# A change to a kernel

A Trainium2 kernel in raw Bass. Each change is traced through the code before it is run; then its result is given, and at the end why.

## The inputs

The reference program's inputs, by name, type and shape:

~~~text
x: float32 [6250, 256]
src: int32 [100000]
dst: int32 [100000]
L0_gnn_W_self: float32 [256, 256]
L0_gnn_W_neigh: float32 [256, 256]
L0_gnn_b: float32 [256]
L0_ffn_gamma: float32 [256]
L0_ffn_beta: float32 [256]
L0_ffn_Wr: float32 [256, 8]
L0_ffn_br: float32 [8]
L0_ffn_W1: float32 [8, 256, 512]
L0_ffn_b1: float32 [8, 512]
L0_ffn_W2: float32 [8, 512, 256]
L0_ffn_b2: float32 [8, 256]
~~~

## The kernel

This version passes the check below. Parts that the changes do not touch are left out, as marked.

~~~python
import math
from contextlib import ExitStack
import concourse.bass as bass
from concourse import mybir
P = 128
F32 = mybir.dt.float32
I32 = mybir.dt.int32
U32 = mybir.dt.uint32
ALU = mybir.AluOpType
ACT = mybir.ActivationFunctionType
AX = mybir.AxisListType
EPS = 1e-5
GT = 4
GS = 4
# ... lines 15 to 17 left out
AHEAD = 5
XF = 3
XP = 6
XR = 9
XW = 3
XY = 6
CONSTS = 16
EMPTY = 18
SHARE = 17 * P
# ... lines 27 to 29 left out
DENSE_BLOCKS = (0, 3, 6, 9, 18, 47)
DENSE_GAP = (1.25, 2.3)
MERGE_CLAIMS = ((28, 12), (32, 16), (36, 20), (40, 24), (44, 28))
# ... lines 33 to 38 stand in the diff
FIRST_LIST = 8
LIST_STEP = 4
FINISH_GAP = (3.45, 3.18)
TILE_GAP = 1.75
BLOCK_STEPS = {"turn": (0, 0), "copy": (1, 0), "product": (2, 1), "x1": (3, 1), "root": (3, 1), "normal": (4, 2),
# ... lines 44 to 46 left out
TILE_STEPS = {"turn": (0, 0), "copy": (1, 0), "hidden": (2, 1), "bias": (3, 1), "gelu": (3, 1), "result": (4, 2),
              "weigh": (5, 2), "store": (7, 4), "add": (9, 5)}
DENSE_STEPS = {"hidden": (0, 0), "bias": (1, 0), "gelu": (1, 0), "result": (2, 1), "sum": (3, 1)}
def plan(NB, NG, NE):
# ... lines 51 to 55 left out
    late = NB - 5
# ... lines 57 to 66 left out
        for step, at in BLOCK_STEPS.items():
# ... lines 68 to 74 left out
    at = 0.0
# ... lines 76 to 79 left out
    at = 0.0
# ... lines 81 to 92 left out
    dense_at = {step: [] for step in DENSE_STEPS}
    tile_at = {step: [] for step in TILE_STEPS}
    slot = 0
    for at, is_tile, i in sorted(runs):
        slot = max(slot + 1, math.ceil(at))
# ... lines 98 to 104 left out
    tile_at["add"] = [max(tile_at["add"][:j + 1]) for j in range(len(tight))]
    merges = []
    at = 0
    claimed = [(lists[[n for n, _ in lists].index(n)][1], upto) for n, upto in MERGE_CLAIMS]
    for tiles, upto in (*claimed, (lists[-1][1] - NE, LAST_CLAIM), (lists[-1][1], NB - 3)):
        at = max(at, tile_at["add"][tiles - 1] + 4)
# ... lines 111 to 115 left out
def build(nc, x, src, dst, w_self, w_neigh, b_gnn, gamma, beta, w_r, b_r, w1, b1, w2, b2, out):
    NP, D = x.shape
    NB = NP // P
    NT = src.shape[1]
    NG = NT // GT
# ... lines 121 to 127 stand in the diff
    first_of = [sum(CHUNKS[:c]) for c in range(len(CHUNKS) + 1)]
    LC_N = len(CHUNKS)
    assert CAP >= NP + P and NE * SHARE % (2 * P) == 0
    assert first_of[-1] == NB and NG % GS == 0 and NJ_ALL <= P and DK == 2 and NE == 8
    done_at, block_at, dense_at, lists, tile_at, list_of, order, merges = plan(NB, NG, NE)
    NJ = len(list_of)
# ... lines 134 to 140 stand in the diff
    rank = [n - sum(d < n for d in DENSE_BLOCKS) for n in range(NB)]
    for d, n in enumerate(DENSE_BLOCKS):
        assert n + 2 >= NB or dense_at["sum"][NE * d] < block_at["choose"][n + 2]
        assert d < 1 or dense_at["hidden"][NE * d - 1] <= block_at["copy_normal"][n]
    for step, of_tile in (("hidden", "hidden"), ("bias", "bias"), ("gelu", "gelu"), ("result", "result"), ("sum", "weigh")):
        slots_of = [tile_at[of_tile][i] if is_tile else dense_at[step][i] for is_tile, i in order]
        assert all(slots_of[i] < slots_of[i + 1] or order[i][0] and order[i + 1][0] and slots_of[i] == slots_of[i + 1]
                   for i in range(UNITS - 1))
# ... lines 149 to 155 stand in the diff
    unchecked = {"skip_runtime_bounds_check_because": "worked out on the chip from node numbers, within these bounds"}
    with ExitStack() as ctx:
        def sb(name, shape, dt=F32):
            return ctx.enter_context(nc.sbuf_tensor(name, shape, dt))
        def sem(name):
            return ctx.enter_context(nc.semaphore(name))
        bank = [ctx.enter_context(nc.psum_tensor(f"bank{i}", [P, 512], F32)) for i in range(8)]
        turned_b, hidden_b, result_b, sums_b, product_b, small_b = bank[2:8]
# ... lines 164 to 171 left out
        agg = sb("agg", [P, NB + 1, D + 1])
        ring = sb("ring", [P, GS * GT, D + 1])
        onehot = sb("onehot", [P, GS, GT, P])
        onehot_flat = onehot[:, :, :, :].rearrange("p a b c -> p (a b c)")
# ... lines 176 to 183 left out
        b2_sb = sb("b2_sb", [P, NE, D])
# ... lines 185 to 187 left out
        iota = sb("iota", [P, P])
        iota_p = sb("iota_p", [P, 1])
# ... lines 190 to 198 left out
        empty_row = sb("empty_row", [P, R])
        src_sb = sb("src_sb", [P, NT], I32)
        dst_i = sb("dst_i", [P, NT], I32)
# ... lines 202 to 208 stand in the diff
        in_second = sb("in_second", [P, NG])
        n_missed = sb("n_missed", [P, 2])
        missed_i = sb("missed_i", [1, 1], I32)
# ... lines 212 to 219 left out
        rows = [sb(f"rows{s}", [P, 2, R]) for s in range(XP)]
# ... lines 221 to 234 left out
        places = sb("places", [P, NE])
# ... lines 236 to 247 left out
        reach = sb("reach", [1, NJ_ALL, NE])
        list_f = sb("list_f", [1, 2, NJ_ALL])
        list_i = sb("list_i", [1, NJ_ALL, 2], I32)
        end_i = sb("end_i", [1, NE], I32)
# ... lines 252 to 271 stand in the diff
        var_ready, root_ready, stats_ready, feat_ready = (sem(n) for n in ("var_ready", "root_ready", "stats_ready", "feat_ready"))
        table_out = sem("table_out")
        trash_out = sem("trash_out")
        base_ready, base_bc, miss_sum, miss_bc, miss_ready = (
            sem(n) for n in ("base_ready", "base_bc", "miss_sum", "miss_bc", "miss_ready"))
        chain = sem("chain")
        gathered = [sem(f"gathered{q}") for q in range(GS)]
        hot_ready, summed, added = (sem(n) for n in ("hot_ready", "summed", "added"))
# ... lines 280 to 282 left out
        class Pass:
# ... lines 284 to 331 left out
            def unit(self, j):
                return unit_of_tile[j] if self.planned else j
            def slot(self, n, depth):
                return n % depth if self.planned else 0
            def use(self, n, depth):
                return n // depth + 1 if self.planned else n + 1
            def freed(self, n, depth):
                return max(n - depth + 1, 0) if self.planned else n
        main, again = Pass("p", True), Pass("r", False)
# ... lines 341 to 353 stand in the diff
        def blocks_in(t, step, ahead=0):
            return [n for n in range(NB) if block_at[step][n] - ahead == t]
        def routed_in(t, step):
            return [n for n in blocks_in(t, step) if n < LAST and n not in DENSE_BLOCKS]
        def tiles_in(t, step, ahead=0):
            return [j for j in range(NJ) if tile_at[step][j] - ahead == t]
        def early_in(t, step, ahead=0):
            return [u for u in range(EARLY) if dense_at[step][u] - ahead == t]
        def merges_in(t, ahead=0):
            return [i for i in range(STAGE_MERGES) if merges[i][2] - ahead == t]
        def merges_beside(e):
            return range(STAGE_MERGES + sum(MERGES_BESIDE[:e]), min(STAGE_MERGES + sum(MERGES_BESIDE[:e + 1]), len(merges)))
        def tiles_put(hold, S, count):
            if S.planned:
                for k in range(2):
                    hold(S.y_put[k], 16 * ((count + 1 - k) // 2))
            else:
                hold(S.y_put[0], 16 * count)
        def x1_of(S, n):
            return agg[:, NB - 1 - n, 0:D] if S.planned else agg[:, bass.ds(n, 1), 0:D].rearrange("p o d -> p (o d)")
        def slots_at(S, n):
            return slots_of[:, NB - 1 - n, :] if S.planned else slot_1[:, :]
# ... lines 376 to 379 left out
        def _(sp):
            def hold(s, v):
                if isinstance(v, int) and v == 0:
                    return
                sp.wait_ge(s, v)
                if not isinstance(v, int):
                    sp.sem_inc(gate_sp, 1)
# ... lines 387 to 400 left out
            sp.dma_start(bg_sb[:, :], b_gnn.broadcast_to([P, D])).then_inc(small_in, 16)
            sp.dma_start(wr_sb[:, :, :], w_r.rearrange("(k p) n -> p k n", p=P)).then_inc(small_in, 16)
            sp.dma_start(br_sb[:, :], b_r.broadcast_to([P, NE])).then_inc(small_in, 16)
            sp.dma_start(gb_sb[:, 0, :], gamma).then_inc(small_in, 16)
            sp.dma_start(gb_sb[:, 1, :], beta).then_inc(small_in, 16)
            def load_nodes(S, n, b):
                s = S.slot(n, XF)
# ... lines 408 to 416 stand in the diff
                    for m in range(max(rank[n] - XP + 1, 0), rank[n] + 1):
                        sp.wait_ge(S.scattered[m % XP], 32 * (m // XP + 1))
                else:
                    sp.wait_ge(S.scattered[0], 32 * (n + 1))
            def close_lists(S, n_lists):
                sp.wait_ge(S.listed, n_lists)
                for e0 in range(0, NE, 4):
                    ends = load_values(mybir.EngineType.SP, end_i[0:1, e0:e0 + 4], NE * CAP - P, **unchecked)
                    for end in ends:
                        sp.dma_start(rows_tab[bass.ds(end, P), :], empty_row[:, :]).then_inc(S.ends_out, 16)
# ... lines 427 to 434 left out
            def load_rows(S, j):
                s = S.slot(j, XR)
                hold(S.y_set, S.freed(j, XR))
                at, = load_values(mybir.EngineType.SP, list_i[0:1, bass.ds(j, 1), 1], NE * CAP + (EMPTY - 1) * P, **unchecked)
                sp.dma_start(row[s][:, :], rows_tab[bass.ds(at, P), :]).then_inc(S.row_in[s], 16)
            def load_w1_of(S, j):
# ... lines 441 to 443 left out
                sp.dma_start(w1_of[w], w1[bass.ds(e, 1), :, :].rearrange("o (k p) h -> p (o k) h", p=P)).then_inc(S.w1_in[w], 16)
            def store_rows(S, j):
                if S.planned:
                    tiles_put(hold, S, max(j - 1, 0))
# ... lines 448 to 453 stand in the diff
                sp.dma_start(expert_out[bass.ds(at, P), :], y_out[S.slot(j, XY)][:, :]).then_inc(S.y_put[S.slot(j, 2)], 16)
            load_nodes(main, 0, NB - 1)
            seen = -1
            for t in range(END):
                if t in range(1, 2 * HK, 2):
                    k = t // 2
                    sp.wait_ge(summed, t)
                    sp.dma_start(w2_sb[:, k, :, :], w2[:, k * P:(k + 1) * P, :].rearrange("e p d -> p e d")).then_inc(w2_in, 16)
                if t == 2 * HK + 1:
                    sp.wait_ge(summed, t)
                    sp.dma_start(b1_sb[:, :, :], b1).then_inc(w2_in, 16)
                    sp.dma_start(b2_sb[:, :, :], b2.broadcast_to([P, NE * D]).rearrange("p (e d) -> p e d", e=NE)).then_inc(w2_in, 16)
                if 2 * HK + 2 <= t < 2 * HK + 2 + EMPTY:
                    i = t - (2 * HK + 2)
                    sp.dma_start(rows_tab[NE * SHARE + i * P:NE * SHARE + (i + 1) * P, :], empty_row[:, :]).then_inc(trash_out, 16)
# ... lines 469 to 479 stand in the diff
                for u in early_in(t, "hidden", 2):
                    load_early_w1(u)
                for u in early_in(t, "sum", -1):
# ... lines 483 to 497 left out
            if DENSE_BLOCKS[-1] == LAST - 1:
                sp.wait_ge(added, NG)
                store_dense(len(DENSE_BLOCKS) - 1)
            for i in range(STAGE_MERGES, len(merges)):
                store_merged(i)
            sp.wait_ge(d_sum, 2 * (EARLY + NE))
# ... lines 504 to 510 stand in the diff
                sp.dma_start(dst_i[:, :], dst).then_inc(dst_in, 16)
                sp.wait_ge(edges_done, 1)
                for i in range(EMPTY):
                    sp.dma_start(rows_tab[NE * CAP + i * P:NE * CAP + (i + 1) * P, :], empty_row[:, :]).then_inc(trash_out, 16)
# ... lines 515 to 519 left out
                sp.wait_ge(trash_out, 16 * (FILLS + 2 * EMPTY + 1))
# ... lines 521 to 523 left out
                with sp.Fori(1, NJ_ALL) as j:
                    load_rows(again, j)
# ... lines 526 to 532 stand in the diff
                with sp.Fori(1, NB) as n:
                    merge_again(n)
        @block.gpsimd
        def _(pool):
            def hold(s, v):
                if isinstance(v, int) and v == 0:
                    return
                pool.wait_ge(s, v)
                if not isinstance(v, int):
                    pool.sem_inc(gate_pool, 1)
# ... lines 543 to 566 left out
            def gather(t):
# ... lines 568 to 572 left out
                for i in range(GT):
                    k = g * GT + i
                    pool.indirect_dma_start(group_row(t, i)[:, 0:D], None, x if t < RAW else table,
                                            bass.IndirectOffsetOnAxis(src_sb[:, k:k + 1], 0)).then_inc(gathered[q], 16)
            def scatter_rows(S, n):
# ... lines 578 to 580 left out
                for c in range(2):
                    pool.indirect_dma_start(rows_tab, bass.IndirectOffsetOnAxis(slots_at(S, n)[:, c:c + 1], 0),
                                            rows[s][:, c, :], None).then_inc(S.scattered[s], 16)
# ... lines 584 to 598 stand in the diff
                gather(t)
            pool.wait_ge(table_out, 16 * LC_N)
            for t in range(END):
                if RAW <= t < NG:
# ... lines 603 to 610 stand in the diff
            n_miss = pool.value_load(missed_i[0:1, 0:1], min_val=0, max_val=2 * NT * P)
            with pool.If(n_miss > 0):
                pool.wait_ge(dst_in, 32)
                pool.memset(ring[:, 0, D:D + 1], 1.0).then_inc(ring_ones, 1)
                with pool.Fori(0, NT) as t:
                    pool.wait_ge(m_sum, NB * t + 1)
                    pool.tensor_copy(idx[:, 0:1], src_sb[:, bass.ds(t, 1)]).then_inc(m_idx, 1)
                    pool.wait_ge(m_idx, t + 1)
                    pool.sem_inc(gate_pool, 1)
                    pool.indirect_dma_start(ring[:, 0, 0:D], None, table,
                                            bass.IndirectOffsetOnAxis(idx[:, 0:1], 0)).then_inc(m_gathered, 16)
# ... lines 622 to 625 left out
                def take_again(n):
                    hold(edges_done, n * 16 + 1)
# ... lines 628 to 634 stand in the diff
                    take_again(n)
        @block.scalar
        def _(act):
            def hold(s, v):
                if isinstance(v, int) and v == 0:
                    return
                act.wait_ge(s, v)
                if not isinstance(v, int):
                    act.sem_inc(gate_act, 1)
            act.dma_start(dst_i[:, :], dst).then_inc(dst_in, 16)
            x_v = x.rearrange("(p b) d -> p b d", p=P)
            for c in range(1, LC_N, 2):
                s = slice(first_of[c], first_of[c + 1])
                act.dma_start(xs[:, s, :], x_v[:, s, :]).then_inc(x_in[c], 16)
# ... lines 649 to 655 stand in the diff
                act.activation(rstd[:, lo:hi], mv[:, lo:hi, 1], ACT.Sqrt, bias=eps_1[:, 0:1]).then_inc(root_ready, 1)
            def raw_root_of(t):
                lo, hi = t * GT, (t + 1) * GT
                act.wait_ge(var_ready, LC_N + t + 1)
                act.activation(rstd[:, lo:hi], mv[:, lo:hi, 1], ACT.Sqrt, bias=eps_1[:, 0:1]).then_inc(root_ready, 1)
            def raw_normal(t):
                act.wait_ge(stats_ready, LC_N + t + 1)
                for i in range(t * GT, (t + 1) * GT):
                    r = group_row(t, i - t * GT)[:, 0:D]
                    last = act.activation(r, r, ACT.Identity, bias=nmr[:, i:i + 1], scale=rstd[:, i:i + 1])
# ... lines 666 to 669 left out
            for c in range(LC_N):
                lo, hi = first_of[c], first_of[c + 1]
# ... lines 672 to 751 left out
                for j in tiles_in(t, "copy"):
# ... lines 753 to 790 left out
        def _(pe):
            def hold(s, v):
                if isinstance(v, int) and v == 0:
                    return
                pe.wait_ge(s, v)
                if not isinstance(v, int):
                    pe.sem_inc(gate_pe, 1)
# ... lines 798 to 876 left out
            def hidden(S, u, turned):
# ... lines 878 to 880 left out
                for c in range(HK):
                    for k in range(DK):
                        last = pe.matmul(hidden_b[:, c * P:(c + 1) * P], w1_of[w][:, k, c * P:(c + 1) * P],
# ... lines 884 to 888 left out
            def result_free(i):
                if i:
                    is_tile, k = order[i - 1]
                    if is_tile:
                        pe.wait_ge(main.c_y, k + 1)
                    else:
                        pe.wait_ge(d_sum, 2 * (k + 1))
            def results(S, j):
                s = S.slot(S.unit(j), 2)
# ... lines 898 to 903 stand in the diff
                for k in range(HK):
                    last = pe.matmul(result_b[:, 0:D], hid[s][:, k, :],
                                     w2_sb[:, k, bass.ds(e, 1), :].rearrange("p o d -> p (o d)"), start=(k == 0), stop=(k == HK - 1))
                last.then_inc(S.result, 1)
# ... lines 908 to 917 stand in the diff
                if e == 0:
                    pe.wait_ge(main.normal_copied, NB)
# ... lines 920 to 923 left out
                for c in range(HK):
                    for k in range(DK):
                        last = pe.matmul(dense_hidden_b[e % 2][:, c * P:(c + 1) * P], w1_of[w][:, k, c * P:(c + 1) * P],
                                         normal_t[LAST % 2][:, k, :], start=(k == 0), stop=(k == DK - 1))
                last.then_inc(d_hidden, 1)
            def dense_result(e):
# ... lines 930 to 934 left out
                for k in range(HK):
                    last = pe.matmul(dense_result_b[e % 2][:, 0:D], hid[e % 2][:, k, :], w2_sb[:, k, e, :],
                                     start=(k == 0), stop=(k == HK - 1))
                last.then_inc(d_result, 1)
            for t in range(END):
                for n in blocks_in(t, "turn"):
                    turn_sums(main, n, NB - 1 - n)
                for j in tiles_in(t, "turn"):
                    turn_row(main, j)
                for u in early_in(t, "hidden"):
                    if u % NE == 0:
                        pe.wait_ge(main.normal_copied, DENSE_BLOCKS[u // NE] + 1)
# ... lines 947 to 960 left out
                for n in blocks_in(t, "turn_normal"):
# ... lines 962 to 967 stand in the diff
                    early_result(u)
                for j in tiles_in(t, "result"):
# ... lines 970 to 974 left out
                if t == CLAIMS:
                    pe.wait_ge(miss_sum, 1)
                    pe.matmul(small_b[0:1, 0:1], n_missed[:, 0:1], ones[:, 0:1], start=True, stop=True).then_inc(miss_bc, 1)
# ... lines 978 to 1009 left out
        def _(dve):
            def hold(s, v):
                if isinstance(v, int) and v == 0:
                    return
                dve.wait_ge(s, v)
                if not isinstance(v, int):
                    dve.sem_inc(gate_dve, 1)
            links = [0]
            def link(ins):
                links[0] += 1
                ins.then_inc(chain, 1)
                dve.wait_ge(chain, links[0])
            def linker(s, first, count):
                done = [0]
                def after(ins):
                    done[0] += 1
                    assert done[0] <= count
                    ins.then_inc(s, 1)
                    hold(s, first + done[0])
                return after
# ... lines 1030 to 1033 left out
            def moments_of(c):
                lo, hi = first_of[c], first_of[c + 1]
                dve.wait_ge(x_in[c], 16)
                for b in range(lo, hi):
                    last = dve.bn_stats(stats[:, b, :], xs[:, b, :])
                link(last)
                for b in range(lo, hi):
                    last = dve.bn_aggr(mv[:, b, :], stats[:, b, :])
                last.then_inc(var_ready, 1)
            def raw_moments(t):
                lo, hi = t * GT, (t + 1) * GT
                dve.wait_ge(feat_ready, hi)
                dve.wait_ge(gathered[t % GS], 16 * GT * (t // GS + 1))
                for i in range(lo, hi):
                    last = dve.bn_stats(stats[:, i, :], group_row(t, i - lo)[:, 0:D])
                link(last)
                for i in range(lo, hi):
                    last = dve.bn_aggr(mv[:, i, :], stats[:, i, :])
                last.then_inc(var_ready, 1)
# ... lines 1053 to 1062 stand in the diff
            def targets():
                link(dve.scalar_tensor_tensor(out=inside[:, :], in0=inside[:, :], scalar=0.0, in1=target[:, :],
                                              op0=ALU.is_ge, op1=ALU.mult))
# ... lines 1066 to 1069 left out
            for c in range(LC_N):
                lo, hi = first_of[c], first_of[c + 1]
# ... lines 1072 to 1086 left out
            def one_hots(t):
# ... lines 1088 to 1090 left out
                dve.tensor_tensor(onehot[:, q, :, :], iota[:, :].unsqueeze(1).broadcast_to([P, GT, P]),
                                  target[:, g * GT:(g + 1) * GT].unsqueeze(2).broadcast_to([P, GT, P]),
                                  ALU.is_equal).then_inc(hot_ready, 1)
# ... lines 1094 to 1097 left out
            raw_moments(1)
            one_hots(1)
# ... lines 1100 to 1109 stand in the diff
                link(dve.tensor_scalar(inside[:, :], inside[:, :], -1.0, 1.0, ALU.mult, ALU.add))
                link(dve.tensor_reduce(n_missed[:, 0:1], inside[:, :], AX.X, ALU.add))
                link(dve.tensor_reduce(fine[:, 0:1], down, AX.X, ALU.add))
                link(dve.tensor_tensor(n_missed[0:1, 0:1], n_missed[0:1, 0:1], fine[:, 0:1], ALU.add))
                for n in range(NB - 1):
                    f, g = NB - 1 - n, NG - 1 - done_at[n]
                    last = dve.tensor_copy(claim[:, f - 1:f], block_i[:, g:g + 1])
# ... lines 1117 to 1182 left out
            def slots(S, n, b):
                s, s2 = S.slot(S.nth(n), XP), S.slot(n, 2)
                after = linker(S.c_place, 3 * S.nth(n), 3)
                hold(S.placed, S.nth(n) + 1)
# ... lines 1187 to 1192 stand in the diff
                if not S.planned:
                    dve.tensor_copy(slots_of[:, bass.ds(NB - 1 - n, 1), :].rearrange("p o c -> p (o c)"), slot_f[:, :])
                hold(S.shared, n + 1)
                dve.scalar_tensor_tensor(out=rows[s][:, :, D], in0=signs[:, :], scalar=share[s2][:, 0:1], in1=half[:, :],
                                         op0=ALU.mult, op1=ALU.add).then_inc(S.rows_set, 1)
# ... lines 1198 to 1245 left out
            def share_claim():
                k = len(MERGE_CLAIMS)
                link(dve.tensor_scalar(fresh[:, :], small_b[0:1, D + 32:D + 32 + NE], float(SHARE - P), None, ALU.is_gt))
                link(dve.tensor_reduce(late[:, k:k + 1], fresh[:, :], AX.X, ALU.add))
                link(dve.scalar_tensor_tensor(out=fresh[:, :], in0=first_pass[:, :], scalar=float(P), in1=snap[:, k, :],
# ... lines 1251 to 1265 stand in the diff
                hold(S.result, S.freed(u, 2))
                hold(S.hidden, u + 1)
# ... lines 1268 to 1270 left out
            def weighted(S, j, e):
                y = y_out[S.slot(j, XY)]
# ... lines 1273 to 1281 stand in the diff
                dve.wait_ge(main.chosen, n + 1)
                dve.wait_ge(main.shared, n + 1)
                after = linker(d_share, first, 3)
                after(dve.scalar_tensor_tensor(out=two_shares[:, :], in0=signs[:, :], scalar=share[s][:, 0:1], in1=half[:, :],
                                               op0=ALU.mult, op1=ALU.add))
                after(dve.tensor_scalar(spread[0][:, :], choice[s][:, 0, :], two_shares[:, 0:1], None, ALU.mult))
                after(dve.scalar_tensor_tensor(out=spread[1][:, :], in0=choice[s][:, 1, :], scalar=two_shares[:, 1:2],
                                               in1=spread[0][:, :], op0=ALU.mult, op1=ALU.add))
            def early_sum(u):
                y, e = x1_of(main, DENSE_BLOCKS[u // NE]), u % NE
                if u:
                    dve.wait_ge(d_sum, 2 * u)
                dve.scalar_tensor_tensor(out=y, in0=b2_sb[:, e, :], scalar=spread[1][:, e:e + 1], in1=y,
                                         op0=ALU.mult, op1=ALU.add).then_inc(d_sum, 1)
                dve.wait_ge(d_sum, 2 * u + 1)
                dve.wait_ge(main.result, unit_of_dense[u] + 1)
                dve.scalar_tensor_tensor(out=y, in0=result_b[:, 0:D], scalar=spread[1][:, e:e + 1], in1=y,
                                         op0=ALU.mult, op1=ALU.add).then_inc(d_sum, 1)
# ... lines 1300 to 1323 left out
            for t in range(END):
# ... lines 1325 to 1371 left out
                for e in dense_in(t - 1):
                    dense_sum(e)
                    for i in merges_beside(e):
# ... lines 1375 to 1394 stand in the diff
            with dve.If(n_miss > 0):
                dve.wait_ge(dst_in, 32)
                dve.tensor_copy(target[:, :], dst_i[:, :])
                for b in range(NB):
                    last = dve.memset(agg[:, b, :], 0.0)
                last.then_inc(m_add, 1)
# ... lines 1401 to 1432 left out
                tile_again(0)
                with dve.Fori(1, NJ_ALL) as j:
# ... lines 1435 to 1442 stand in the diff
                    merge_again(n)
def kernel(x, src, dst, L0_gnn_W_self, L0_gnn_W_neigh, L0_gnn_b, L0_ffn_gamma, L0_ffn_beta, L0_ffn_Wr, L0_ffn_br,
# ... lines 1445 to 1475 left out
~~~

## The check

Each version is built for the chip and then run in the instruction-level simulator with its race detector on. The run must end, and the outputs must be finite and agree with the reference within bounds. A version can fail by a data race, a semaphore race, a deadlock, NaN or inf, wrong values, a read of memory that it has not written, or a refusal by the build. The simulator fills memory that was never written with NaN and refuses most reads of bytes that still belong to an earlier tile.

## Change 1, to the kernel above

~~~diff
--- before.py
+++ after.py
@@ -33,6 +33,7 @@
 LAST_CLAIM = 40
 MERGES_BESIDE = (3, 3, 3, 2, 2, 2, 2, 2)
 TILES_BEHIND = 2
+RUN = 64
 MERGE_BUFFERS = 15
 MERGE_SEMS = 4
 STAGE_BUFFERS = 3
@@ -121,7 +122,8 @@
     DK = D // P
     NE, _, H = w1.shape
     HK = H // P
-    R = D + 1
+    R = D + 2
+    Y = D + 1
     NJ_ALL = (2 * NP + NE * (P - 1)) // P
     CAP = 3 * SHARE
     FILLS = NE * SHARE // (2 * P)
@@ -134,7 +136,7 @@
     EARLY = NE * len(DENSE_BLOCKS)
     UNITS = EARLY + NJ
     STAGE_MERGES = len([at for n, tiles, at in merges if at is not None])
-    merge_buffer = [i % STAGE_BUFFERS if i < STAGE_MERGES else (i - STAGE_MERGES) % MERGE_BUFFERS for i in range(len(merges))]
+    merge_buffer = [None if i < STAGE_MERGES else (i - STAGE_MERGES) % MERGE_BUFFERS for i in range(len(merges))]
     merge_use = [merge_buffer[:i].count(merge_buffer[i]) for i in range(len(merges))]
     unit_of_tile = [order.index((True, j)) for j in range(NJ)]
     unit_of_dense = [order.index((False, u)) for u in range(EARLY)]
@@ -149,7 +151,7 @@
     DENSE = max(block_at["router"][NB - 1], tile_at["hidden"][-1] + 1)
     END = max(tile_at["add"][-1] + 1, DENSE + NE + 1)
     table = nc.dram_tensor("feature_table", [NP, D], F32, kind="Internal").ap()
-    expert_out = nc.dram_tensor("expert_out", [NE * CAP + EMPTY * P, D], F32, kind="Internal").ap()
+    expert_out = nc.dram_tensor("expert_out", [NE * CAP + EMPTY * P, Y], F32, kind="Internal").ap()
     rows_tab = nc.dram_tensor("expert_rows", [NE * CAP + EMPTY * P, R], F32, kind="Internal").ap()
     def load_values(engine, row, most, **check):
         return nc.values_load_multi_w_load_instructions(row, engines=[engine], min_val=0, max_val=most, **check)[1]
@@ -202,7 +204,7 @@
         inside = sb("inside", [P, NT])
         target = sb("target", [P, NT])
         idx = sb("idx", [P, 1], I32)
-        base_i = sb("base_i", [P, NG], I32)
+        base_i = sb("base_i", [P, NG + 2 * NE], I32)
         block_i = sb("block_i", [1, NG], I32)
         in_first = sb("in_first", [P, NG])
         base_f = in_first[0:1, :]
@@ -252,20 +254,29 @@
         spread = [sb(f"spread{c}", [P, NE]) for c in range(2)]
         two_shares = sb("two_shares", [P, 2])
         dense_t = dst_i[:, 0:DK * P].bitcast(F32).rearrange("p (k t) -> p k t", k=DK)
-        assert 2 * D + DK * P <= NT
-        pair = [sb(f"pair{k}", [P, 2 * D]) for k in range(STAGE_BUFFERS - 1)]
+        assert 2 * Y + DK * P <= NT
+        pairs = sb("pairs", [P, 2 * (STAGE_BUFFERS - 1) * Y])
+        pair = [pairs[:, 2 * k * Y:2 * (k + 1) * Y] for k in range(STAGE_BUFFERS - 1)]
+        runs_in = pairs[:, :].rearrange("p (h y) -> p h y", y=Y)
+        assert 2 * (STAGE_BUFFERS - 1) * P == NE * RUN and P % RUN == 0
+        starts = base_i[0:1, 0:(STAGE_MERGES + 1) * NE].rearrange("o (k e) -> o k e", e=NE)
+        assert (STAGE_MERGES + 1) * NE <= NG + 2 * NE and all(rank[merges[i][0]] == i for i in range(STAGE_MERGES))
         ring_flat = ring[:, :, :].rearrange("p a b -> p (a b)")
-        merge_b = [dst_i[:, DK * P:DK * P + 2 * D].bitcast(F32), *(m[:, :] for m in pair)]
-        merge_b += [ring_flat[:, k * 2 * D:(k + 1) * 2 * D] for k in range(GS * GT * (D + 1) // (2 * D))]
-        merge_b += [onehot_flat[:, k * 2 * D:(k + 1) * 2 * D] for k in range(MERGE_BUFFERS - len(merge_b))]
+        merge_b = [dst_i[:, DK * P:DK * P + 2 * Y].bitcast(F32), *pair]
+        merge_b += [ring_flat[:, k * 2 * Y:(k + 1) * 2 * Y] for k in range(GS * GT * (D + 1) // (2 * Y))]
+        merge_b += [onehot_flat[:, k * 2 * Y:(k + 1) * 2 * Y] for k in range(GS * GT * P // (2 * Y))]
+        merge_b += [target[:, 0:2 * Y]]
+        assert len(merge_b) == MERGE_BUFFERS
+        run_hot = merge_b[0][:, 0:NE * RUN].rearrange("p (h t) -> p h t", t=P)
         again_b = merge_b[0]
         snap = sb("snap", [1, len(MERGE_CLAIMS) + 1, NE])
         first_pass = sb("first_pass", [1, NE])
-        late = sb("late", [1, len(MERGE_CLAIMS) + 4])
+        late = sb("late", [1, len(MERGE_CLAIMS) + 5])
+        tags = sb("tags", [P, NE * RUN // P])
         row = [sb(f"row{s}", [P, R]) for s in range(XR)]
         row_t = [sb(f"row_t{s}", [P, DK, P]) for s in range(2)]
-        in_scratch = NT // D
-        y_out = [inside[:, s * D:(s + 1) * D] for s in range(in_scratch)] + [sb(f"y_out{s}", [P, D]) for s in range(in_scratch, XY)]
+        in_scratch = NT // Y
+        y_out = [inside[:, s * Y:(s + 1) * Y] for s in range(in_scratch)] + [sb(f"y_out{s}", [P, Y]) for s in range(in_scratch, XY)]
         small_in, dst_in, src_in, w2_in = (sem(n) for n in ("small_in", "dst_in", "src_in", "w2_in"))
         x_in = [sem(f"x_in{c}") for c in range(LC_N)]
         consts, agg_zero, ring_ones = (sem(n) for n in ("consts", "agg_zero", "ring_ones"))
@@ -341,13 +352,15 @@
         d_hidden, d_biased, d_gelu, d_result, d_sum, d_share, d_out = (
             sem(n) for n in ("d_hidden", "d_biased", "d_gelu", "d_result", "d_sum", "d_share", "d_out"))
         halved, merged = sem("halved"), sem("merged")
+        runs_landed, runs_hot, runs_sum, runs_added = x_in[STAGE_BUFFERS:STAGE_BUFFERS + 4]
+        X_IN = 16
         taken = [sem(f"taken{k}") for k in range(MERGE_SEMS)]
         assert len(x_in) >= STAGE_BUFFERS and len(merges) - STAGE_MERGES <= MERGE_BUFFERS + STAGE_BUFFERS
         LAST = NB - 1
         block = ctx.enter_context(nc.Block())
         def group_row(t, i):
             if GS <= t < RAW:
-                return rows[2 * (t - GS) + i // 2][:, i % 2, :]
+                return rows[2 * (t - GS) + i // 2][:, i % 2, 0:D + 1]
             return ring[:, (t if t < GS else t - RAW + GS) % GS * GT + i, :]
         def nodes(t, b):
             return t[bass.ds(b * P, P), :]
@@ -408,9 +421,26 @@
                 hold(S.x1_set, S.freed(n, XF))
                 sp.dma_start(xf[s][:, :], nodes(x, b)).then_inc(S.node_in[s], 16)
                 sp.dma_start(ff[s][:, :], nodes(table, b)).then_inc(S.node_in[s], 16)
+            tiles_stored, runs_fetched = [0], [0]
+            def fetch_runs(i):
+                n, tiles, at = merges[i]
+                assert tiles_stored[0] >= tiles
+                if i:
+                    sp.wait_ge(runs_sum, X_IN + i)
+                sp.wait_ge(main.rows_set, rank[n] + 1)
+                tiles_put(hold, main, tiles_stored[0])
+                for e0 in range(0, NE, 4):
+                    firsts = load_values(mybir.EngineType.SP, starts[0:1, i, e0:e0 + 4], NE * CAP, **unchecked)
+                    for e, first in enumerate(firsts, e0):
+                        p0, h = e * RUN % P, e * RUN // P
+                        sp.dma_start(runs_in[p0:p0 + RUN, h, :], expert_out[bass.ds(first, RUN), :]).then_inc(runs_landed, 16)
+                runs_fetched[0] += 1
+            def store_added(i):
+                sp.wait_ge(runs_added, X_IN + i + 1)
+                sp.dma_start(nodes(out, NB - 1 - merges[i][0]), x1_of(main, merges[i][0])).then_inc(d_out, 16)
             def store_merged(i):
                 k = merge_buffer[i]
-                sp.wait_ge(merged, i + 1)
+                sp.wait_ge(merged, i - STAGE_MERGES + 1)
                 sp.dma_start(nodes(out, NB - 1 - merges[i][0]), merge_b[k][:, 0:D]).then_inc(x_in[k] if k < STAGE_BUFFERS else d_out, 16)
             def all_placed(S, n):
                 if S.planned:
@@ -448,6 +478,9 @@
                 else:
                     hold(S.y_put[0], 16 * j)
                 hold(S.y_set, j + 1)
+                if S.planned and runs_fetched[0]:
+                    sp.wait_ge(runs_landed, X_IN + 16 * NE * runs_fetched[0])
+                tiles_stored[0] += 1
                 if S.planned and j == 0:
                     sp.wait_ge(trash_out, 16 * (FILLS + EMPTY + 1))
                 at, = load_values(mybir.EngineType.SP, list_i[0:1, bass.ds(j, 1), 1], NE * CAP + (EMPTY - 1) * P, **unchecked)
@@ -469,11 +502,13 @@
                 for i in range(FILLS):
                     if t == 2 * HK + 2 + i // 2:
                         two = expert_out[2 * P * i:2 * P * (i + 1), :].rearrange("(p c) d -> p c d", c=2)
-                        sp.dma_start(two, empty_row[:, 0:D].unsqueeze(1).broadcast_to([P, 2, D])).then_inc(trash_out, 16)
+                        sp.dma_start(two, empty_row[:, 0:Y].unsqueeze(1).broadcast_to([P, 2, Y])).then_inc(trash_out, 16)
                 for j in tiles_in(t, "store"):
                     store_rows(main, j)
-                for i in merges_in(t, -1):
-                    store_merged(i)
+                for i in merges_in(t):
+                    fetch_runs(i)
+                for i in merges_in(t, -3):
+                    store_added(i)
                 for n in blocks_in(t, "turn", 2):
                     if n:
                         load_nodes(main, n, NB - 1 - n)
@@ -504,7 +539,7 @@
             sp.dma_start(nodes(out, 0), agg[:, 0, 0:D]).then_inc(d_out, 16)
             for k in range(STAGE_BUFFERS):
                 sp.wait_ge(x_in[k], 16 * (merge_buffer.count(k) + 1))
-            sp.wait_ge(d_out, 16 * (len(DENSE_BLOCKS) + 1 + len([k for k in merge_buffer if k >= STAGE_BUFFERS])))
+            sp.wait_ge(d_out, 16 * (len(DENSE_BLOCKS) + 1 + STAGE_MERGES + len([k for k in merge_buffer[STAGE_MERGES:] if k >= STAGE_BUFFERS])))
             sp.wait_ge(miss_ready, 1)
             n_miss = sp.value_load(missed_i[0:1, 0:1], min_val=0, max_val=2 * NT * P)
             with sp.If(n_miss > 0):
@@ -526,7 +561,7 @@
                     load_w1_of(again, j)
                     store_rows(again, j)
                 def merge_again(n):
-                    hold(merged, n + (len(merges) + 1))
+                    hold(merged, n + (len(merges) - STAGE_MERGES + 1))
                     sp.dma_start(nodes(out, n), again_b[:, 0:D]).then_inc(edges_done, 16)
                     hold(edges_done, n * 16 + 17)
                 merge_again(0)
@@ -584,15 +619,16 @@
             def take_rows(i):
                 n, tiles, at = merges[i]
                 k = merge_buffer[i]
-                if k >= STAGE_BUFFERS:
-                    pool.wait_ge(summed, NG)
-                else:
+                m = i - STAGE_MERGES
+                pool.wait_ge(summed, NG)
+                if k < STAGE_BUFFERS:
+                    pool.wait_ge(runs_sum, X_IN + STAGE_MERGES)
                     pool.wait_ge(x_in[k], 16 * (merge_use[i] + 1))
-                pool.wait_ge(taken[i % MERGE_SEMS], 32 * (i // MERGE_SEMS))
+                pool.wait_ge(taken[m % MERGE_SEMS], 32 * (m // MERGE_SEMS))
                 tiles_put(hold, main, tiles)
                 for c in range(2):
-                    pool.indirect_dma_start(merge_b[k][:, c * D:(c + 1) * D], None, expert_out[0:NE * SHARE, :],
-                                            bass.IndirectOffsetOnAxis(slots_at(main, n)[:, c:c + 1], 0)).then_inc(taken[i % MERGE_SEMS], 16)
+                    pool.indirect_dma_start(merge_b[k][:, c * Y:(c + 1) * Y], None, expert_out[0:NE * SHARE, :],
+                                            bass.IndirectOffsetOnAxis(slots_at(main, n)[:, c:c + 1], 0)).then_inc(taken[m % MERGE_SEMS], 16)
             pool.wait_ge(src_in, 16)
             pool.wait_ge(ring_ones, 1 + 2 * (RAW - GS))
             for t in range(RAW):
@@ -603,8 +639,6 @@
                     gather(t)
                 for n in routed_in(t, "scatter"):
                     scatter_rows(main, n)
-                for i in merges_in(t):
-                    take_rows(i)
             for i in range(STAGE_MERGES, len(merges)):
                 take_rows(i)
             pool.wait_ge(miss_ready, 1)
@@ -628,7 +662,7 @@
                     pool.tensor_copy(slot_2[:, :], slots_of[:, bass.ds(NB - 1 - n, 1), :].rearrange("p o c -> p (o c)")).then_inc(m_idx, 1)
                     hold(m_idx, n + (NT + 1))
                     for c in range(2):
-                        pool.indirect_dma_start(again_b[:, c * D:(c + 1) * D], None, expert_out,
+                        pool.indirect_dma_start(again_b[:, c * Y:(c + 1) * Y], None, expert_out,
                                                 bass.IndirectOffsetOnAxis(slot_2[:, c:c + 1], 0)).then_inc(m_gathered, 16)
                 take_again(0)
                 with pool.Fori(1, NB) as n:
@@ -649,7 +683,7 @@
             act.wait_ge(consts, CONSTS)
             act.activation(nscale[0][:, :], eps_2[:, 0:1], ACT.Sqrt)
             def clear(lo, hi):
-                act.copy(agg[:, lo:hi, :], empty_row[:, :].unsqueeze(1).broadcast_to([P, hi - lo, R])).then_inc(agg_zero, 1)
+                act.copy(agg[:, lo:hi, :], empty_row[:, 0:D + 1].unsqueeze(1).broadcast_to([P, hi - lo, D + 1])).then_inc(agg_zero, 1)
             def root_of(c):
                 lo, hi = first_of[c], first_of[c + 1]
                 act.wait_ge(var_ready, c + 1)
@@ -898,6 +932,9 @@
                 hold(S.gelu, S.unit(j) + 1)
                 if S.planned:
                     result_free(S.unit(j))
+                    if runs_summed[0]:
+                        pe.wait_ge(runs_added, X_IN + runs_summed[0])
+                    units_done[0] = S.unit(j) + 1
                 else:
                     hold(S.c_y, j)
                 e, = load_values(mybir.EngineType.PE, list_i[0:1, bass.ds(j, 1), 0], NE - 1, **unchecked)
@@ -908,10 +945,25 @@
             def early_result(u):
                 hold(main.gelu, unit_of_dense[u] + 1)
                 result_free(unit_of_dense[u])
+                if runs_summed[0]:
+                    pe.wait_ge(runs_added, X_IN + runs_summed[0])
+                units_done[0] = unit_of_dense[u] + 1
                 for k in range(HK):
                     last = pe.matmul(result_b[:, 0:D], hid[unit_of_dense[u] % 2][:, k, :], w2_sb[:, k, u % NE, :],
                                      start=(k == 0), stop=(k == HK - 1))
                 last.then_inc(main.result, 1)
+            units_done, runs_summed = [0], [0]
+            def sum_runs(i):
+                pe.wait_ge(runs_landed, X_IN + 16 * NE * (i + 1))
+                pe.wait_ge(runs_hot, X_IN + i + 1)
+                result_free(units_done[0])
+                if i:
+                    pe.wait_ge(runs_added, X_IN + i)
+                halves = NE * RUN // P
+                for h in range(halves):
+                    last = pe.matmul(result_b[:, 0:D], run_hot[:, h, :], runs_in[:, h, 0:D], start=(h == 0), stop=(h == halves - 1))
+                last.then_inc(runs_sum, 1)
+                runs_summed[0] += 1
             dense_hidden_b, dense_result_b = (hidden_b, bank[0]), (result_b, bank[1])
             def dense_hidden(e):
                 w = (UNITS + e) % XW
@@ -962,6 +1014,8 @@
                     turn_normal(main, n)
                 for n in blocks_in(t, "product"):
                     product(main, n)
+                for i in merges_in(t, -2):
+                    sum_runs(i)
                 for u in early_in(t, "result"):
                     if u == 0:
                         pe.wait_ge(w2_in, 16 * (HK + 2))
@@ -1053,10 +1107,10 @@
             def base_offsets():
                 dve.wait_ge(base_bc, 1)
                 dve.wait_ge(consts, CONSTS)
-                link(dve.tensor_copy(base_i[:, :], product_b[:, 0:NG]))
+                link(dve.tensor_copy(base_i[:, 0:NG], product_b[:, 0:NG]))
                 by_group = inside[:, :].rearrange("p (g t) -> p g t", t=GT)
                 link(dve.tensor_tensor(by_group, dst_i[:, :].rearrange("p (g t) -> p g t", t=GT),
-                                       base_i[:, :].unsqueeze(2).broadcast_to([P, NG, GT]), ALU.subtract))
+                                       base_i[:, 0:NG].unsqueeze(2).broadcast_to([P, NG, GT]), ALU.subtract))
             def low_bits():
                 dve.tensor_scalar(dst_i[:, :], dst_i[:, :], P - 1, None, ALU.bitwise_and)
                 link(dve.tensor_scalar(target[:, :], inside[:, :], float(P), None, ALU.is_lt))
@@ -1100,10 +1154,10 @@
             raw_scales(1)
             down = reach[:, :, :].rearrange("o j e -> o (j e)")[:, 0:NG]
             dve.memset(down, 0.0)
-            link(dve.tensor_scalar(block_i[:, :], base_i[0:1, :], 7, None, ALU.arith_shift_right))
+            link(dve.tensor_scalar(block_i[:, :], base_i[0:1, 0:NG], 7, None, ALU.arith_shift_right))
             link(dve.tensor_tensor(down[:, 1:NG], base_i[0:1, 1:NG], base_i[0:1, 0:NG - 1], ALU.is_lt))
-            link(dve.tensor_scalar(base_i[:, :], base_i[:, :], P - 1, None, ALU.bitwise_and))
-            link(dve.tensor_scalar(in_second[:, :], base_i[:, :], iota_p[:, 0:1], None, ALU.is_gt))
+            link(dve.tensor_scalar(base_i[:, 0:NG], base_i[:, 0:NG], P - 1, None, ALU.bitwise_and))
+            link(dve.tensor_scalar(in_second[:, :], base_i[:, 0:NG], iota_p[:, 0:1], None, ALU.is_gt))
             link(dve.tensor_scalar(in_first[:, :], in_second[:, :], -1.0, 1.0, ALU.mult, ALU.add))
             dve.wait_ge(agg_zero, 4)
             def claims():
@@ -1187,6 +1241,10 @@
                 after(dve.tensor_tensor(places[:, :], small_b[:, D + 16:D + 16 + NE], caps[:, 0:NE], ALU.add))
                 after(dve.tensor_tensor(chosen_place[:, :, :], choice[s2][:, :, :],
                                         places[:, :].unsqueeze(1).broadcast_to([P, 2, NE]), ALU.mult))
+                if S.planned and rank[n] <= STAGE_MERGES:
+                    dve.tensor_copy(starts[0:1, rank[n], :], places[0:1, :])
+                if S.planned:
+                    dve.tensor_scalar(rows[s][:, :, D + 1], iota_p[:, 0:1].broadcast_to([P, 2]), float(P * n + 1), None, ALU.add)
                 dve.tensor_tensor(placed_so_far[:, :], placed_so_far[:, :], both[s2][:, :], ALU.add).then_inc(S.acc_set, 1)
                 after(dve.tensor_reduce(slot_f[:, :], chosen_place[:, :, :], AX.X, ALU.add))
                 dve.tensor_scalar(slots_at(S, n), slot_f[:, :], float(NE * (SHARE if S.planned else CAP) - 1), None, ALU.min)
@@ -1251,15 +1309,32 @@
                                               op0=ALU.mult, op1=ALU.is_lt))
                 dve.tensor_scalar(late[:, k + 2:k + 3], rest_upto[:, 0:1], float(lists[-1][1] - lists[-2][1] - NE), None, ALU.is_gt)
                 link(dve.tensor_reduce(late[:, k + 1:k + 2], fresh[:, :], AX.X, ALU.add))
-                link(dve.tensor_reduce(late[:, k + 3:k + 4], late[:, 0:k + 3], AX.X, ALU.add))
-                dve.tensor_tensor(missed_i[:, :], late[:, k + 3:k + 4], n_missed[0:1, 1:2], ALU.add).then_inc(miss_ready, 1)
+                spans = reach[:, 0:STAGE_MERGES, :]
+                link(dve.tensor_tensor(spans, starts[0:1, 1:STAGE_MERGES + 1, :], starts[0:1, 0:STAGE_MERGES, :], ALU.subtract))
+                link(dve.tensor_scalar(spans, spans, float(RUN), None, ALU.is_gt))
+                link(dve.tensor_reduce(late[:, k + 3:k + 4], spans.rearrange("o k e -> o (k e)"), AX.X, ALU.add))
+                link(dve.tensor_reduce(late[:, k + 4:k + 5], late[:, 0:k + 4], AX.X, ALU.add))
+                dve.tensor_tensor(missed_i[:, :], late[:, k + 4:k + 5], n_missed[0:1, 1:2], ALU.add).then_inc(miss_ready, 1)
             def add_rows(i):
                 k = merge_buffer[i]
                 m = merge_b[k]
-                after = linker(halved, i, 1)
-                dve.wait_ge(taken[i % MERGE_SEMS], 32 * (i // MERGE_SEMS + 1))
-                after(dve.tensor_tensor(m[:, 0:D], m[:, 0:D], m[:, D:2 * D], ALU.add))
+                q = i - STAGE_MERGES
+                after = linker(halved, q, 1)
+                dve.wait_ge(taken[q % MERGE_SEMS], 32 * (q // MERGE_SEMS + 1))
+                after(dve.tensor_tensor(m[:, 0:D], m[:, 0:D], m[:, Y:Y + D], ALU.add))
                 dve.tensor_tensor(m[:, 0:D], m[:, 0:D], x1_of(main, merges[i][0]), ALU.add).then_inc(merged, 1)
+            def hot_runs(i):
+                dve.wait_ge(runs_landed, X_IN + 16 * NE * (i + 1))
+                if i:
+                    dve.wait_ge(runs_sum, X_IN + i)
+                link(dve.tensor_scalar(tags[:, :], runs_in[:, :, D], float(-P * merges[i][0] - 1), None, ALU.add))
+                halves = NE * RUN // P
+                dve.tensor_tensor(run_hot, iota[:, :].unsqueeze(1).broadcast_to([P, halves, P]),
+                                  tags[:, :].unsqueeze(2).broadcast_to([P, halves, P]), ALU.is_equal).then_inc(runs_hot, 1)
+            def add_runs(i):
+                x1 = x1_of(main, merges[i][0])
+                dve.wait_ge(runs_sum, X_IN + i + 1)
+                dve.tensor_tensor(x1, x1, result_b[:, 0:D], ALU.add).then_inc(runs_added, 1)
             def expert(j):
                 return load_values(mybir.EngineType.DVE, list_i[0:1, bass.ds(j, 1), 0], NE - 1, **unchecked)[0]
             def hidden_bias(S, u, e):
@@ -1273,9 +1348,10 @@
                 after = linker(S.c_y, j, 1)
                 tiles_put(hold, S, S.freed(j, XY))
                 hold(S.result, S.unit(j) + 1)
-                after(dve.tensor_tensor(y[:, :], result_b[:, 0:D], b2_sb[:, bass.ds(e, 1), :].rearrange("p o d -> p (o d)"),
+                dve.tensor_copy(y[:, D:Y], row[S.slot(j, XR)][:, D + 1:R])
+                after(dve.tensor_tensor(y[:, 0:D], result_b[:, 0:D], b2_sb[:, bass.ds(e, 1), :].rearrange("p o d -> p (o d)"),
                                         ALU.add))
-                dve.tensor_scalar(y[:, :], y[:, :], row[S.slot(j, XR)][:, D:D + 1], None, ALU.mult).then_inc(S.y_set, 1)
+                dve.tensor_scalar(y[:, 0:D], y[:, 0:D], row[S.slot(j, XR)][:, D:D + 1], None, ALU.mult).then_inc(S.y_set, 1)
             dense_hidden_b, dense_result_b = (hidden_b, bank[0]), (result_b, bank[1])
             def dense_shares(n, first):
                 s = n % 2
@@ -1375,20 +1451,27 @@
                         add_rows(i)
                 for n in blocks_in(t, "x1"):
                     x1_sums(main, n)
-                for u in early_in(t, "sum"):
-                    if u % NE == 0:
-                        dense_shares(DENSE_BLOCKS[u // NE], 3 * (u // NE))
-                    if DENSE_BLOCKS[u // NE] == LAST - 1:
-                        dve.wait_ge(added, t - 1)
-                    early_sum(u)
-                for j in tiles_in(t, "weigh"):
-                    weighted(main, j, of_tile.pop(j))
+                def unit_sums(now):
+                    for u in early_in(t, "sum"):
+                        if (dense_at["result"][u] == t) == now:
+                            if u % NE == 0:
+                                dense_shares(DENSE_BLOCKS[u // NE], 3 * (u // NE))
+                            if DENSE_BLOCKS[u // NE] == LAST - 1:
+                                dve.wait_ge(added, t - 1)
+                            early_sum(u)
+                    for j in tiles_in(t, "weigh"):
+                        if (tile_at["result"][j] == t) == now:
+                            weighted(main, j, of_tile.pop(j))
+                unit_sums(False)
+                for i in merges_in(t, -2):
+                    add_runs(i)
+                unit_sums(True)
                 if 1 <= t < NG:
                     group_sums(t)
                 for n in blocks_in(t, "turn"):
                     degrees(main, n, NB - 1 - n)
-                for i in merges_in(t):
-                    add_rows(i)
+                for i in merges_in(t, -1):
+                    hot_runs(i)
             for i in range(STAGE_MERGES + sum(MERGES_BESIDE), len(merges)):
                 add_rows(i)
             n_miss = dve.value_load(missed_i[0:1, 0:1], min_val=0, max_val=2 * NT * P)
@@ -1435,8 +1518,8 @@
                     tile_again(j)
                 def merge_again(n):
                     hold(m_gathered, n * 32 + (16 * NT + 32))
-                    dve.tensor_tensor(again_b[:, 0:D], again_b[:, 0:D], again_b[:, D:2 * D], ALU.add).then_inc(halved, 1)
-                    hold(halved, n + (len(merges) + 1))
+                    dve.tensor_tensor(again_b[:, 0:D], again_b[:, 0:D], again_b[:, Y:Y + D], ALU.add).then_inc(halved, 1)
+                    hold(halved, n + (len(merges) - STAGE_MERGES + 1))
                     dve.tensor_tensor(again_b[:, 0:D], again_b[:, 0:D], x1_of(again, n), ALU.add).then_inc(merged, 1)
                 merge_again(0)
                 with dve.Fori(1, NB) as n:
~~~

### Trace

1. Diff in order.
- `RUN = 64`; `R = D + 2`, `Y = D + 1`.
- Stage merges lose their `merge_buffer`.
- `expert_out` becomes Y wide.
- `base_i` grows by 2*NE columns, and `starts` is a view of it.
- `pairs`/`runs_in` replace `pair`; `run_hot` lies in `merge_b[0]`, which is in `dst_i`.
- `late` gets one more column; `tags` is new; `y_out` is Y wide.
- `x_in[3..6]` serve as `runs_landed`, `runs_hot`, `runs_sum`, `runs_added`.
- SP: `fetch_runs`, `store_added`, a landed wait in `store_rows`, new totals.
- Pool: `take_rows` serves only the tail and is renumbered by m.
- PE: `sum_runs` into `result_b`, plus waits in `results` and `early_result`.
- DVE: tags and starts in `slots`, span check, `hot_runs`, `add_runs`, tag copy in `weighted`, split `unit_sums`.

2. Shapes. DK == 2 gives D = 256, Y = 257, R = 258. `pairs` is [P, 1028], and `runs_in` is [P, 4, 257]. NE*RUN = 512 = 2*2*128, so the assert holds. Run e lands at p0 = 64*(e%2), h = e//2; e = 7 gives p0 = 64, h = 3. `run_hot` needs 512 of the 514 columns of `merge_b[0]`, which starts after `dense_t`. `merge_b` counts 1 + 2 + (16*257//514 = 8) + (2048//514 = 3) + 1 = 15, as asserted. Growth per partition is a few hundred bytes, plus possibly one `y_out`.

3. Does the tag arithmetic hold? The rows of block n carry p + 128n + 1. `tags` becomes tag - 128n - 1 = p, and `iota` equality gives hot[row, p]. The matmul sums hot.T @ run over four halves, with start at h = 0 and stop at h = 3. Both choices of a token lie in different experts' runs, so both are added once. Filler rows hold tag 0, giving at most -1, so they match nothing. Their data are finite, because FILLS writes `empty_row` over NE*SHARE rows, and the first store waits `trash_out` for that. Tag copying in `weighted` takes `row[:, D+1:R]` and leaves it unscaled, since the multiply covers 0:D only. Correct.

4. Is the run start right? `starts[rank]` takes `places[0:1, :]`. Whether partition 0's prefix is exclusive is decided in left-out lines. An exclusive prefix gives the block's start. The mean count is 128*2/8 = 32 per expert, and any span above 64 enters `late[k+3]`, then `missed_i`, which selects the second pass. `late` has 10 columns with k = 5; the reduce reads 0..8, all written, and writes 9.

5. Does the new `rows[s][:, :, D + 1]` write precede release of the slot by the old scatter? It stands before `hold(S.shared, n + 1)`. `hold(S.placed, ...)` precedes it. A placement follows the choice, the choice the router product, and that the transposed normals of the new block. If the normals' writer waits for the scatter, as it must for 0:D, this write is ordered too; that writer is left out. In the second pass the column is not rewritten, yet `rows[0]` was written in the first, so nothing unwritten is read.

6. `starts` over `base_i`: its last printed readers, `in_second` and the bit mask, are linked DVE instructions before `claims`. SP waits `rows_set` at `rank[n] + 1`, incremented by a later DVE instruction than the copy; the Trainium skill's PSUM page says the VectorE queue is strict FIFO. The copy of `places` also comes after the linked `chosen_place`.

7. Semaphores. `x_in[3]` holds 16 from its load. Fetch 0 adds 8*16 = 128, and the waits are for 144; fetch 1 waits `runs_sum` at 17 first, so its increments start after 144 was seen, and the wait is for 272. A middle fetch i = 10 is awaited at 16 + 1408 = 1424. This never lets a later DMA fill an earlier count, which the Trainium skill's DMA page warns of. `runs_hot`, `runs_sum`, `runs_added` go 17, 18, ... each by one engine. The unpack needs seven entries of `x_in`; CHUNKS is left out.

8. DRAM order. `fetch_runs` does `tiles_put(hold, main, tiles_stored[0])`, so every issued store has landed. Each later planned store waits `X_IN + 16 * NE * runs_fetched`, so no store overlaps a fetch. Tail `take_rows` reads only.

9. SBUF reuse. Fetch i waits `runs_sum` for i-1, so PE has left `runs_in`; that sum waited `runs_hot`, so DVE has finished with the tag column. `hot_runs(i)` waits `runs_sum` before rewriting `run_hot`. Tail buffers 0..2 wait `runs_sum` at X_IN + STAGE_MERGES. `target` as buffer 14 is taken after `summed` NG, when every one-hot has been used. In the second pass DVE rewrites `target` only after `dst_in` 32, which SP issues after its `d_out` wait.

10. PSUM `result_b`. `sum_runs` waits `result_free(units_done[0])`, so the last unit has been read, and the previous `runs_added`. The next unit waits `runs_added` before its matmul. `add_runs` waits the sum. Only one PSUM input, and x1 is in SBUF: legal. What of `dense_result(0)`, which also uses `result_b` and gained no wait? Its guards are in left-out lines. If the last stage merge's add precedes the dense bias on DVE, the dense hidden-to-result chain orders it; the slot cap is in `plan`, left out. This remains open.

11. Can consecutive merges deadlock? Take merges at slots 50 and 51. SP in slot 51 waits sum 0, on PE in slot 52. PE there needs the hot of DVE slot 51 and the fetch of SP slot 50; the printed SP preloads run two slots ahead, so slot 52's inputs were issued in slot 50. `result_free` needs a unit whose result was in slot 51 or earlier, and DVE does it in `unit_sums(False)` at the latest, before `add_runs`. A unit with its result in slot 52 waits `runs_added` on PE and is read after the add, in `unit_sums(True)` if it is read in the same slot. A single undivided loop would have locked here; the split avoids it.

12. Totals. Each stage merge adds 16 to `d_out`, counted by `+ STAGE_MERGES`, provided at + 3 < END. The tail numbers `halved`, `merged`, `taken` from zero; first-use waits are 0, and m = 15 waits `x_in[0]` at 32, given by the store of m = 0. The second pass holds `len(merges) - STAGE_MERGES + 1`, consistent on SP and DVE.

13. Weighing. No fault closes on the printed lines. The remaining hazards are the last merges near the dense phase (step 10), the slot bound at + 3, and the length of `x_in`. The riskiest new access is the matmul into `result_b` between units; `result_free(units_done[0])` and the `runs_added` waits close it. A pass is expected; a race on `result_b` would be the leading alternative.

Verdict before the run: it passes the check (chance of passing: 73 in 100).

### Result

The version passed the check. It also gave the right result on a Trainium2 chip.

## Why change 1 passed

A near version deadlocked:

~~~text
DeadlockException: Deadlock detected!
simulate(): machine quiescent with 9 timeline(s) still parked — deadlock:
  Core 0: PE waits for DVE, DVE waits for PE.
  The program has branches, so an instruction said to be still to come may never run.
  Core 0: PE is stuck at I-15201 (EventSemaphore, just before kernel.py:964): p_c_y (Sem181) is 48 and must be >= 49. DVE I-26125 (TensorTensor, kernel.py:1352) would add 1, but comes 12 instructions after I-30993, where DVE is stuck; 42 more instructions would add to it.
[cut]
~~~

From that version to this one:

~~~diff
--- before.py
+++ after.py
@@ -990,6 +990,4 @@
                 last.then_inc(d_result, 1)
             for t in range(END):
-                for i in merges_in(t, -2):
-                    sum_runs(i)
                 for n in blocks_in(t, "turn"):
                     turn_sums(main, n, NB - 1 - n)
@@ -1017,4 +1015,6 @@
                 for n in blocks_in(t, "product"):
                     product(main, n)
+                for i in merges_in(t, -2):
+                    sum_runs(i)
                 for u in early_in(t, "result"):
                     if u == 0:
~~~

The place most easily broken is where `sum_runs(i)` stands in PE's slot. It calls `result_free(units_done[0])`, so PE halts until DVE has read the last unit out of `result_b`. In the same slot DVE does `x1_sums` and other work before `unit_sums(False)`, and some of that needs PE's work of this slot. `BLOCK_STEPS` gives both "product" and "x1" the second value 1, which likely puts them in one slot for late blocks.

The near version called `sum_runs` first, before `turn_sums`, the turns and `product`. Its message shows PE stuck with `p_c_y` at 48, needing 49: the wait `pe.wait_ge(main.c_y, k + 1)` for tile 48. The add, DVE I-26125, comes 12 instructions after I-30993, where DVE itself waits for PE. The message cuts off which PE result that is.

Here `sum_runs` follows `product(main, n)`, so PE has issued that work before it halts. It still precedes the slot's results, and `unit_sums(False)`, `add_runs`, `unit_sums(True)` match that order on DVE.

The rule comes from the code and the message: each engine meets its waits in its written order, so work the other engine needs first must precede the wait. The passing run and the chip run agree.

The trace in hindsight. Step 11 decided the forecast: it matched `result_free`, `add_runs` and the two `unit_sums` calls. It did not ask what PE issues before `sum_runs` in the slot, nor what DVE waits for before `unit_sums(False)`, and that is the cycle the near version met; the reasons for the pass were thus incomplete. Its claim that an undivided loop locks is not run.

The result settles the doubts of steps 7, 10 and 12 for this build: `x_in` has at least seven entries, no race on `result_b` with the dense phase was reported, and the totals were met. Steps 4, 5 and 10 rested partly on left-out lines: the prefix in `places`, the writer of `rows`, and the guards of `dense_result`.

To carry over. When a new step on one engine waits for another engine's consumer within a planned slot, list what the first engine issues after that wait and check that the other engine needs none of it before reaching the consumer.
